# A change to a kernel

A Trainium2 kernel in raw Bass. Each change is traced through the code before it is run; then its result is given, and at the end why.

## The inputs

The reference program's inputs, by name, type and shape:

~~~text
x: float32 [8, 128, 512]
ctx_4096: float32 [8, 128, 512]
g_xattn: float32 [1]
g_ffn: float32 [1]
L0_ffn_gate_qweight: int32 [64, 1376]
L0_ffn_gate_scales: float32 [4, 1376]
L0_ffn_gate_qzeros: int32 [4, 172]
L0_ffn_gate_g_idx: int32 [512]
L0_ffn_up_qweight: int32 [64, 1376]
L0_ffn_up_scales: float32 [4, 1376]
L0_ffn_up_qzeros: int32 [4, 172]
L0_ffn_up_g_idx: int32 [512]
L0_ffn_down_qweight: int32 [172, 512]
L0_ffn_down_scales: float32 [10, 512]
L0_ffn_down_qzeros: int32 [10, 64]
L0_ffn_down_g_idx: int32 [1376]
~~~

## The kernel

This version passes the check below. Parts that the changes do not touch are left out, as marked.

~~~python
from contextlib import ExitStack
import concourse.bass as bass
from concourse import mybir
from concourse.alu_op_type import AluOpType as ALU
ACT = mybir.ActivationFunctionType
F32 = mybir.dt.float32
F16 = mybir.dt.float16
BF16 = mybir.dt.bfloat16
I32 = mybir.dt.int32
U8 = mybir.dt.uint8
AX_X = mybir.AxisListType.X
ABSMAX = bass.bass_isa.ReduceOp.absmax
P = 128
XBITS = 10
WBITS = 10
# ... lines 16 to 21 stand in the diff
    names = [f"d{n}" for n in range(len(ap.shape) - 1)]
    return ap.rearrange(f"p {' '.join(names)} -> p ({' '.join(names)})") if len(names) > 1 else ap
# ... lines 24 to 42 stand in the diff
    INTER = gate_q.shape[1]
    GI, GD = gate_s.shape[0], down_s.shape[0]
    KT = D // P
    NT = -(-INTER // P)
    NPAD = NT * P
    HALF = B * S // 2
    BH = HALF // S
    LASTK = INTER - (NT - 1) * P
    TABLE = 2 * NPAD + D
    SCALE = float(S) ** -0.5
    assert S == P and D == 512 and HALF == 512 and KT == 4 and NT == 11 and GD <= 32
    with ExitStack() as stack:
        def sb(name, shape, dt):
            return stack.enter_context(nc.sbuf_tensor(name, shape, dt))
        def sem(name):
            return stack.enter_context(nc.semaphore(name))
        EARLY = B * D + 4 * 2 * D
        shared = sb("shared", [P, EARLY + TABLE], F32)
        ctx_sb = shared[:, 0:B * D].rearrange("p (b d) -> p b d", b=B)
# ... lines 62 to 69 stand in the diff
        qw = sb("qw", [P, 2, NPAD], I32)
        qd = sb("qd", [P, NT, D], I32)
        wd = qd[:, :, :].bitcast(F16).rearrange("p i (a n) -> p i a n", a=2)
        w_hi = sb("w_hi", [P, NT, 2, KT * P], F16)
        w_lo = sb("w_lo", [P, NT, 2, KT * P], F16)
        table_s = sb("table_s", [P, TABLE], BF16)
        table_z = sb("table_z", [32, TABLE], BF16)
        ZW = (2 * INTER + D) // 8
        zq = sb("zq", [P, ZW], I32)
        z8 = sb("z8", [P, TABLE], U8)
        onehot = sb("onehot", [P, 2 * D + NPAD], BF16)
        work = sb("work", [P, 10 * D], F32)
# ... lines 82 to 88 stand in the diff
        ident = sb("ident", [P, P], F32)
        scale_flat = sb("scale_flat", [P, 2 * GI * INTER // P + GD * D // P], F32)
        lane = sb("lane", [P, 4], I32)
        pick = sb("pick", [P, 1], F32)
        half_pow = sb("half_pow", [P, 1], F32)
        gates = sb("gates", [P, 2], F32)
        tanhs = sb("tanhs", [P, 2], F32)
# ... lines 96 to 99 left out
        c_w = top2[:, 6:9]
        kappa = top2[:, 9:10]
        silu_scale = top2[:, 10:11]
        tau_a = top2[:, 11:12]
        tau = top2[:, 12:13]
        stats = sb("stats", [P, 2, B, 6], F32)
        mv = sb("mv", [P, 2, B, 2], F32)
        veps = sb("veps", [P, 2, B], F32)
        rstd = sb("rstd", [P, 2, B], F32)
# ... lines 109 to 123 stand in the diff
        qw_in, qd_in = sem("qw_in"), sem("qd_in")
        const_made, ident_made, rows_cleared = sem("const_made"), sem("ident_made"), sem("rows_cleared")
        lane_made = sem("lane_made")
        stats_made, mv_made, veps_made, rstd_made, shift_made = (sem(n) for n in ("stats_made", "mv_made", "veps_made", "rstd_made", "shift_made"))
        normed_made, query_made = sem("normed_made"), sem("query_made")
        turned, turned_copied = sem("turned"), sem("turned_copied")
        scored, max_made, bias_made, exp_made = sem("scored"), sem("max_made"), sem("bias_made"), sem("exp_made")
        inv_made, probs_made, valued, x2_made = sem("inv_made"), sem("probs_made"), sem("valued"), sem("x2_made")
        n_turned, n_hi_made, n_lo_made = sem("n_turned"), sem("n_hi_made"), sem("n_lo_made")
        part1_made, rest1_made, part2_made, part3_made = (sem(n) for n in ("part1_made", "rest1_made", "part2_made", "part3_made"))
        zeros_step, zeros_made = sem("zeros_step"), sem("zeros_made")
        idx_step, onehot_made = sem("idx_step"), sem("onehot_made")
# ... lines 136 to 151 stand in the diff
            a = GI * INTER // P
# ... lines 153 to 174 stand in the diff
                sp.dma_start(qd[0:8 * rows, i, :], src).then_inc(qd_in, 16)
            sp.wait_ge(part3_made, len(CHUNKS))
            sp.dma_start(idx_i[1], column(down_i, 0, INTER)).then_inc(idx_down_in, 16)
            with sp.Fori(0, B) as m:
                sp.wait_ge(out_formed, m + 1)
                sp.dma_start(out[bass.ds(m, 1)].rearrange("a s d -> (a s) d"), x_sb[:, bass.ds(m, 1), :].rearrange("p a d -> p (a d)")).then_inc(stored, 16)
            sp.wait_ge(stored, 16 * B)
        @block.gpsimd
        def _(pool):
# ... lines 184 to 191 left out
            pool.iota(lane[:, 0:1], pattern=[[0, 1]], base=0, channel_multiplier=1).then_inc(const_made, 1)
            pool.memset(half_pow[:, :], -0.5).then_inc(const_made, 1)
            def rstds(ln, b):
                n = mv_count[ln, b]
                pool.wait_ge(mv_made, n)
                pool.tensor_scalar(veps[:, ln, b:b + 1], mv[:, ln, b, 1:2], EPS, None, ALU.add).then_inc(veps_made, 1)
                pool.wait_ge(veps_made, n)
                pool.tensor_tensor(rstd[:, ln, b:b + 1], veps[:, ln, b:b + 1], half_pow[:, :], ALU.pow).then_inc(rstd_made, 1)
                pool.wait_ge(rstd_made, n)
# ... lines 201 to 250 stand in the diff
            def ln_stats(ln, b):
                n = mv_count[ln, b]
                if ln == 0:
                    dve.wait_ge(x_in[b], 16)
                else:
                    dve.wait_ge(x2_made, b + 1)
                dve.bn_stats(stats[:, ln, b, :], x_sb[:, b, :]).then_inc(stats_made, 1)
                dve.wait_ge(stats_made, n)
                dve.bn_aggr(mv[:, ln, b, :], stats[:, ln, b, :]).then_inc(mv_made, 1)
# ... lines 260 to 264 left out
            def normalise(b):
# ... lines 266 to 268 left out
                dve.tensor_scalar(probs[:, b % 2, :], probs[:, b % 2, :], smax[:, 3, b:b + 1], None, ALU.mult).then_inc(probs_made, 1)
            def residual(b):
                dve.wait_ge(valued, b + 1)
                if b == 0:
                    dve.wait_ge(tanh_made, 1)
                dve.wait_ge(query_made, b + 1)
                dve.scalar_tensor_tensor(out=x_sb[:, b, :], in0=value_ps, scalar=tanhs[:, 0:1], in1=x_sb[:, b, :],
# ... lines 276 to 282 stand in the diff
                dve.wait_ge(const_made, 3)
                dve.tensor_scalar(lane[:, 1:2], lane[:, 0:1], 31, None, ALU.bitwise_and).then_inc(lane_made, 1)
                dve.tensor_scalar(lane[:, 2:3], lane[:, 0:1], 7, 2, ALU.bitwise_and, ALU.logical_shift_left).then_inc(lane_made, 1)
                dve.memset(lane[:, 3:4], 15).then_inc(lane_made, 1)
                dve.wait_ge(lane_made, 3)
                dve.tensor_copy(pick[:, :], lane[:, 1:2]).then_inc(lane_made, 1)
            def own_tops():
                dve.wait_ge(flat_in, 48)
                a, bb = GI * INTER // P, 2 * GI * INTER // P
# ... lines 292 to 294 left out
            def scalars():
# ... lines 296 to 302 left out
                dve.tensor_scalar(c_w, inv2, 2.0 ** WBITS, None, ALU.mult).then_inc(scalars_made, 1)
                dve.tensor_scalar(kappa, inv2[:, 0:1], 2.0 ** KBITS, None, ALU.mult).then_inc(scalars_made, 1)
                dve.tensor_scalar(silu_scale, exp2[:, 0:1], 2.0 ** -(XBITS + WBITS), None, ALU.mult).then_inc(scalars_made, 1)
                dve.scalar_tensor_tensor(out=tau_a, in0=exp2[:, 0:1], scalar=2.0 ** -(XBITS + 2 * WBITS + KBITS), in1=exp2[:, 1:2],
                                         op0=ALU.mult, op1=ALU.mult).then_inc(scalar_step, 1)
                dve.wait_ge(scalar_step, 4)
# ... lines 309 to 319 stand in the diff
                two = z8[:, 0:2 * NPAD].rearrange("p (a n) -> p a n", a=2)[:, :, 0:INTER].rearrange("p a (b h) -> p a b h", h=2)
                one = z8[:, 2 * NPAD:TABLE].rearrange("p (b h) -> p b h", h=2)
                for h in range(2):
                    dve.tensor_scalar(two[0:GI, :, :, h], zb[0:GI, 0:INTER].rearrange("p (a b) -> p a b", a=2),
                                      4 * h, 15, ALU.logical_shift_right, ALU.bitwise_and).then_inc(zeros_step, 1)
                    dve.tensor_scalar(one[0:GD, :, h], zb[0:GD, INTER:INTER + D // 2],
                                      4 * h, 15, ALU.logical_shift_right, ALU.bitwise_and).then_inc(zeros_step, 1)
            def indices(part):
                groups = (GI, GD)[part]
                if part == 0:
                    dve.wait_ge(idx_in, 32)
                else:
                    dve.wait_ge(idx_down_in, 16)
                dve.tensor_scalar(idx_f[part], idx_i[part], 0.0, float(groups), ALU.is_lt, ALU.mult).then_inc(idx_step, 1)
                dve.wait_ge(idx_step, 3 * part + 1)
                dve.tensor_tensor(idx_f[part], idx_i[part], idx_f[part], ALU.add).then_inc(idx_step, 1)
                dve.wait_ge(idx_step, 3 * part + 2)
                dve.tensor_scalar(idx_f[part], idx_f[part], 0.0, float(groups - 1), ALU.max, ALU.min).then_inc(idx_step, 1)
            def onehots(part):
                dve.wait_ge(idx_step, 3 * part + 3)
                dve.wait_ge(lane_made, 4)
                if part == 0:
                    for tb in range(2):
                        dve.tensor_scalar(onehot[:, tb * D:(tb + 1) * D].rearrange("p (t h r) -> p t h r", t=KT, h=2),
                                          idx_f[0][:, tb * D:(tb + 1) * D].rearrange("p (r t h) -> p t h r", t=KT, h=2),
                                          pick[:, :], None, ALU.is_equal).then_inc(onehot_made, 1)
# ... lines 346 to 413 stand in the diff
                dve.wait_ge(down_ready, m + 1)
                row = flat(x_sb[:, at(m), :])
                dve.scalar_tensor_tensor(out=row, in0=flat(psum[:, at(m), :]), scalar=tau, in1=row,
                                         op0=ALU.mult, op1=ALU.add).then_inc(out_formed, 1)
        @block.scalar
        def _(act):
            def copies(b):
# ... lines 421 to 428 stand in the diff
                    act.wait_ge(turned, b - 1)
                act.activation(query[:, b % 2, :], x_sb[:, b, :], ACT.Identity, bias=shift[:, 0, b:b + 1],
                               scale=rstd[:, 0, b:b + 1]).then_inc(query_made, 1)
            def make_normed(b):
                act.wait_ge(shift_made, mv_count[1, b])
                if b >= 2:
                    act.wait_ge(n_turned, b - 1)
                act.activation(normed[:, b % 2, :].rearrange("p (t h r) -> p t h r", t=KT, h=2),
# ... lines 437 to 449 stand in the diff
                    act.activation(table_z[0:g, lo:hi], z8[0:g, lo:hi], ACT.Copy, bias=1.0).then_inc(zeros_made, 1)
            def exponentials(b):
                act.wait_ge(bias_made, b + 1)
                if b >= 2:
                    act.wait_ge(valued, b - 1)
                act.activation(probs[:, b % 2, :], score_ps, ACT.Exp, bias=smax[:, 1, b:b + 1], scale=SCALE,
# ... lines 456 to 470 stand in the diff
                if s + 1 < B:
                    copies(s + 1)
                if s + 2 < B:
# ... lines 474 to 609 stand in the diff
                    mm.then_inc(down_ready, 1)
_INS = ["x", "ctx_4096", "g_xattn", "g_ffn"] + [f"L0_ffn_{m}_{part}" for m in ("gate", "up", "down")
                                                 for part in ("qweight", "scales", "qzeros", "g_idx")]
_OUTS = [((8, 128, 512), "float32")]
# ... lines 614 to 630 left out
~~~

## The check

Each version is built for the chip and then run in the instruction-level simulator with its race detector on. The run must end, and the outputs must be finite and agree with the reference within bounds. A version can fail by a data race, a semaphore race, a deadlock, NaN or inf, wrong values, a read of memory that it has not written, or a refusal by the build. The simulator fills memory that was never written with NaN and refuses most reads of bytes that still belong to an earlier tile.

## Change 1, to the kernel above

~~~diff
--- before.py
+++ after.py
@@ -16,6 +16,7 @@
 KBITS = -33
 FLOOR = 2.0 ** -30
 EPS = 1e-5
+FIRST_MIXED = 6
 def at(start, size=1):
     return bass.ds(start, size)
 def flat(ap):
@@ -24,19 +25,20 @@
 def wait_if(eng, semaphore, value):
     if not isinstance(value, int) or value > 0:
         eng.wait_ge(semaphore, value)
-def run_first(eng, body):
-    body(0, 0)
-    body(1, 1)
-    with eng.Fori(1, 4) as j:
+def run_first(eng, tile, attention_step):
+    for i in range(5):
+        tile(i, i % 2)
+        attention_step(FIRST_MIXED + i)
+    with eng.Fori(0, 2) as j:
         for u in range(2):
-            body(2 * j + u, u)
-    for i in range(8, 11):
-        body(i, i % 2)
-def run_second(eng, body):
+            tile(2 * j + u + 5, 1 - u)
+    for i in range(9, 11):
+        tile(i, i % 2)
+def run_second(eng, tile):
     with eng.Fori(0, 5) as j:
         for u in range(2):
-            body(2 * j + u, u)
-    body(10, 0)
+            tile(2 * j + u, 1 - u)
+    tile(10, 1)
 def flamingo_gated_block(nc, x, ctx_in, g_xattn, g_ffn, gate_q, gate_s, gate_z, gate_i,
                          up_q, up_s, up_z, up_i, down_q, down_s, down_z, down_i, out):
     B, S, D = x.shape
@@ -62,8 +64,7 @@
         early = [shared[:, (B + 2 * n) * D:(B + 2 * n + 2) * D].rearrange("p (u d) -> p u d", u=2) for n in range(4)]
         query, ctxT, queryT, normed = early
         scale_rows = shared[:, EARLY:EARLY + TABLE]
-        hidden = shared[:, 0:NT * B * S].bitcast(F16).rearrange("p (a i m) -> p a i m", a=2, i=NT)
-        h_hi, h_lo = hidden[:, 0], hidden[:, 1]
+        hidden = shared[:, 0:NT * B * S].bitcast(F16).rearrange("p (h i a m) -> p h i a m", h=2, i=NT, a=2)
         x_sb = sb("x_sb", [P, B, D], F32)
         nT_hi = sb("nT_hi", [P, KT, B * S], F16)
         nT_lo = sb("nT_lo", [P, KT, B * S], F16)
@@ -82,7 +83,7 @@
         idx_i = [work[:, 0:2 * D].bitcast(I32), scale_rows[:, 0:INTER].bitcast(I32)]
         idx_f = [work[:, 2 * D:4 * D], scale_rows[:, INTER:2 * INTER]]
         w_f32 = work[:, 0:4 * D].rearrange("p (u n) -> p u n", u=2)
-        diff = work[:, 4 * D:6 * D]
+        diff = work[:, 4 * D:6 * D].rearrange("p (u n) -> p u n", u=2)
         silu = work[:, 6 * D:8 * D].rearrange("p (u n) -> p u n", u=2)
         h_f32 = work[:, 8 * D:10 * D].rearrange("p (u n) -> p u n", u=2)
         probs = sb("probs", [P, 2, P], F32)
@@ -109,15 +110,9 @@
         shift = sb("shift", [P, 2, B], F32)
         smax = sb("smax", [P, 4, B], F32)
         psum = stack.enter_context(nc.psum_tensor("psum", [P, 8, 512], F32))
-        ctxT_ps = [psum[:, 0], psum[:, 1]]
-        queryT_ps = [psum[:, 2], psum[:, 3]]
-        score_ps = psum[:, 4, 0:P]
-        value_ps = psum[:, 5]
-        nT_ps = [psum[:, 6], psum[:, 7]]
-        s_ps, z_ps = psum[:, 0:2], psum[:, 2:4]
-        gate_ps = [psum[:, 4], psum[:, 5]]
-        up_ps = [psum[:, 6], psum[:, 7]]
-        sd_ps, zd_ps = psum[:, 0], psum[:, 2]
+        ctxT_ps, queryT_ps, nT_ps = psum[:, 0], psum[:, 1], psum[:, 3]
+        score_ps, value_ps = psum[:, 2, 0:P], psum[:, 2]
+        gate_ps, up_ps, s_ps, z_ps = psum[:, 4], psum[:, 5], psum[:, 6], psum[:, 7]
         x_in = [sem(f"x_in{b}") for b in range(B)]
         ctx_loaded = [sem(f"ctx_loaded{b}") for b in range(B)]
         gates_in, flat_in, rows_in, zeros_in, idx_in, idx_down_in = (sem(n) for n in ("gates_in", "flat_in", "rows_in", "zeros_in", "idx_in", "idx_down_in"))
@@ -136,16 +131,22 @@
         qw_unpacked, qd_unpacked = sem("qw_unpacked"), sem("qd_unpacked")
         own_top, all_top, scalar_step, scalars_made, tanh_made = (sem(n) for n in ("own_top", "all_top", "scalar_step", "scalars_made", "tanh_made"))
         gathered, diff_made, w_formed, w_hi_made, w_lo_made = (sem(n) for n in ("gathered", "diff_made", "w_formed", "w_hi_made", "w_lo_made"))
-        acc_ready, silu_made, h_formed, h_hi_made, h_lo_made = (sem(n) for n in ("acc_ready", "silu_made", "h_formed", "h_hi_made", "h_lo_made"))
+        gate_ready, up_ready, silu_made, h_formed, h_hi_made, h_lo_made = (sem(n) for n in ("gate_ready", "up_ready", "silu_made", "h_formed", "h_hi_made", "h_lo_made"))
         down_ready, out_formed, stored = sem("down_ready"), sem("out_formed"), sem("stored")
         block = stack.enter_context(nc.Block())
         def column(vec, lo, n):
             return bass.AP(tensor=vec.tensor, offset=vec.offset + lo, ap=[[0, P], [1, n]])
-        CHUNKS = [(n, min(n + 6 * P, TABLE)) for n in range(0, TABLE, 6 * P)]
-        SPLIT_AT = 3
-        ln_order = [(0, 0), (0, 1), (0, 2)]
-        for s in range(B + 1):
-            ln_order += [(0, s + 3)] * (s + 3 < B) + [(1, s - 1)] * (s >= 1)
+        CHUNKS = [(0, 3 * P), (3 * P, 7 * P), (7 * P, NPAD), None]
+        SPLIT_AT = 1
+        def chunk(tile, c, lo_row=0):
+            if CHUNKS[c] is None:
+                return tile[lo_row:P, 2 * NPAD:TABLE]
+            lo, hi = CHUNKS[c]
+            return tile[lo_row:P, 0:2 * NPAD].rearrange("p (a n) -> p a n", a=2)[:, :, lo:hi]
+        STEPS = B + 3
+        ln_of_step = {s: [(1, s - 1)] * (1 <= s <= B) + [(0, s + 3)] * (s + 3 < B) for s in range(STEPS)}
+        ln_of_step[-1] = [(0, 0), (0, 1), (0, 2)]
+        ln_order = [key for s in range(-1, STEPS) for key in ln_of_step[s]]
         mv_count = {key: n + 1 for n, key in enumerate(ln_order)}
         @block.sync
         def _(sp):
@@ -153,22 +154,21 @@
             small = [(gates[:, 0:1], column(g_xattn, 0, 1), gates_in), (gates[:, 1:2], column(g_ffn, 0, 1), gates_in)]
             small += [(scale_flat[:, lo:hi], src.rearrange("g n -> (g n)").rearrange("(p c) -> p c", p=P), flat_in)
                       for lo, hi, src in ((0, a, gate_s), (a, 2 * a, up_s), (2 * a, 2 * a + GD * D // P, down_s))]
+            small += [(idx_i[0][:, 0:D], column(gate_i, 0, D), idx_in), (idx_i[0][:, D:2 * D], column(up_i, 0, D), idx_in)]
             for r in (0, 64, 96):
                 small += [(scale_rows[r:r + GI, 0:INTER], gate_s, rows_in), (scale_rows[r:r + GI, NPAD:NPAD + INTER], up_s, rows_in),
                           (scale_rows[r:r + GD, 2 * NPAD:TABLE], down_s, rows_in)]
+            small += [(zq[0:GI, 0:INTER // 8], gate_z, zeros_in), (zq[0:GI, INTER // 8:2 * INTER // 8], up_z, zeros_in),
+                      (zq[0:GD, 2 * INTER // 8:ZW], down_z, zeros_in)]
             small += [(qw[64 * h:64 * h + 64, tb, 0:INTER], src, qw_in)
                       for h in range(2) for tb, src in enumerate((gate_q, up_q))]
-            small += [(zq[0:GI, 0:INTER // 8], gate_z, zeros_in), (zq[0:GI, INTER // 8:2 * INTER // 8], up_z, zeros_in),
-                      (zq[0:GD, 2 * INTER // 8:ZW], down_z, zeros_in)]
-            small += [(idx_i[0][:, 0:D], column(gate_i, 0, D), idx_in), (idx_i[0][:, D:2 * D], column(up_i, 0, D), idx_in)]
             for b in range(B):
                 sp.dma_start(x_sb[:, b, :], x[b]).then_inc(x_in[b], 16)
                 sp.dma_start(ctx_sb[:, b, :], ctx_in[b]).then_inc(ctx_loaded[b], 16)
                 if b == 1:
                     sp.wait_ge(rows_cleared, 3)
-                for dst, src, landed in small[5 * (b - 1):5 * b] if 1 <= b < B - 1 else []:
+                for dst, src, landed in small[8 * (b - 1):8 * b] if b else []:
                     sp.dma_start(dst, src).then_inc(landed, 16)
-            assert len(small) <= 5 * (B - 2)
             for i in range(NT):
                 rows = min(P, INTER - i * P) // 8
                 src = bass.AP(tensor=down_q.tensor, offset=down_q.offset + 16 * i * D, ap=[[D, rows], [0, 8], [1, D]])
@@ -201,50 +201,51 @@
                 pool.tensor_scalar(shift[:, ln, b:b + 1], mv[:, ln, b, 0:1], rstd[:, ln, b:b + 1], -1.0,
                                    ALU.mult, ALU.mult).then_inc(shift_made, 1)
             def rest1(c):
-                lo, hi = CHUNKS[c]
                 pool.wait_ge(part1_made, c + 1)
-                pool.tensor_tensor(scale_rows[64:P, lo:hi], scale_rows[64:P, lo:hi], table_s[64:P, lo:hi], ALU.subtract).then_inc(rest1_made, 1)
+                pool.tensor_tensor(chunk(scale_rows, c, 64), chunk(scale_rows, c, 64), chunk(table_s, c, 64), ALU.subtract).then_inc(rest1_made, 1)
                 pool.wait_ge(rest1_made, c + 1)
             def rest2(c):
-                lo, hi = CHUNKS[c]
                 pool.wait_ge(part2_made, c + 1)
-                pool.tensor_tensor(table_s[96:P, lo:hi], scale_rows[96:P, lo:hi], table_s[96:P, lo:hi], ALU.subtract).then_inc(part3_made, 1)
+                pool.tensor_tensor(chunk(table_s, c, 96), chunk(scale_rows, c, 96), chunk(table_s, c, 96), ALU.subtract).then_inc(part3_made, 1)
                 pool.wait_ge(part3_made, c + 1)
-            pool.wait_ge(const_made, 3)
-            for n, (ln, b) in enumerate(ln_order):
-                rstds(ln, b)
-                if n == 5:
+            def low_w_gate_up(i, u):
+                pool.wait_ge(w_hi_made, i + 1)
+                pool.tensor_tensor(flat(w_lo[:, at(i), :, :]), w_f32[:, u, :], flat(w_hi[:, at(i), :, :]), ALU.subtract).then_inc(w_lo_made, 1)
+            def low_w_down(i, u):
+                pool.wait_ge(w_hi_made, NT + i + 1)
+                pool.tensor_tensor(flat(wd[:, at(i), 1]), w_f32[:, u, 0:D], flat(wd[:, at(i), 0]), ALU.subtract).then_inc(w_lo_made, 1)
+            def low_h(half, i, u):
+                pool.wait_ge(h_hi_made, half * NT + i + 1)
+                pool.tensor_tensor(flat(hidden[:, half, at(i), 1, :]), h_f32[:, u, :], flat(hidden[:, half, at(i), 0, :]),
+                                   ALU.subtract).then_inc(h_lo_made, 1)
+            def attention_step(s):
+                for ln, b in ln_of_step[s]:
+                    rstds(ln, b)
+                if s == 1:
                     pool.wait_ge(own_top, 3)
                     pool.partition_all_reduce(top[:, 3:6], top[:, 0:3], P, ABSMAX).then_inc(all_top, 1)
-                c = b + 1 - SPLIT_AT
-                if ln == 1 and 0 <= c <= len(CHUNKS):
-                    pool.wait_ge(shift_made, n + 1)
+                c = s - SPLIT_AT
+                if 0 <= c <= len(CHUNKS):
+                    pool.wait_ge(shift_made, mv_count[ln_of_step[s][-1]])
+                    if s > FIRST_MIXED - 1:
+                        pool.wait_ge(w_lo_made, s - FIRST_MIXED + 3)
                     if c >= 1:
                         rest2(c - 1)
                     if c < len(CHUNKS):
                         rest1(c)
-            def low_w_gate_up(i, u):
-                pool.wait_ge(w_hi_made, i + 1)
-                pool.tensor_tensor(w_lo[:, at(i), :, :].rearrange("p a t n -> p (a t n)"), w_f32[:, u, :],
-                                   w_hi[:, at(i), :, :].rearrange("p a t n -> p (a t n)"), ALU.subtract).then_inc(w_lo_made, 1)
-            def low_w_down(i, u):
-                pool.wait_ge(w_hi_made, NT + i + 1)
-                pool.tensor_tensor(flat(wd[:, at(i), 1]), w_f32[:, u, 0:D], flat(wd[:, at(i), 0]), ALU.subtract).then_inc(w_lo_made, 1)
-            def low_h(half, i, u):
-                n = half * NT + i
-                pool.wait_ge(h_hi_made, n + 1)
-                pool.tensor_tensor(flat(h_lo[:, at(i), half * HALF:(half + 1) * HALF]), h_f32[:, u, :],
-                                   flat(h_hi[:, at(i), half * HALF:(half + 1) * HALF]), ALU.subtract).then_inc(h_lo_made, 1)
             def first_half(i, u):
                 if not isinstance(i, int) or i + 2 < NT:
                     low_w_gate_up(i + 2, u)
                 low_h(0, i, u)
             def second_half(i, u):
-                low_w_down(i, u ^ 1)
-                low_h(1, i, u ^ 1)
-            low_w_gate_up(0, 0)
-            low_w_gate_up(1, 1)
-            run_first(pool, first_half)
+                low_w_down(i, u)
+                low_h(1, i, u)
+            pool.wait_ge(const_made, 3)
+            for s in range(-1, FIRST_MIXED):
+                attention_step(s)
+            for i in range(2):
+                low_w_gate_up(i, i)
+            run_first(pool, first_half, attention_step)
             run_second(pool, second_half)
         @block.vector
         def _(dve):
@@ -276,7 +277,7 @@
                                          op0=ALU.mult, op1=ALU.add).then_inc(x2_made, 1)
             def n_low(b):
                 dve.wait_ge(n_hi_made, b + 1)
-                dve.scalar_tensor_tensor(out=nT_lo[:, :, b * S:(b + 1) * S], in0=nT_ps[b % 2].rearrange("p (t m) -> p t m", t=KT),
+                dve.scalar_tensor_tensor(out=nT_lo[:, :, b * S:(b + 1) * S], in0=nT_ps.rearrange("p (t m) -> p t m", t=KT),
                                          scalar=2.0 ** XBITS, in1=nT_hi[:, :, b * S:(b + 1) * S],
                                          op0=ALU.mult, op1=ALU.subtract).then_inc(n_lo_made, 1)
             def lanes():
@@ -309,11 +310,12 @@
                 dve.wait_ge(tanh_made, 1)
                 dve.scalar_tensor_tensor(out=tau, in0=tau_a, scalar=exp2[:, 2:3], in1=tanhs[:, 1:2],
                                          op0=ALU.mult, op1=ALU.mult).then_inc(scalars_made, 1)
-            def unpack_gate_up():
+            def unpack_gate_up(part):
+                lo, hi = ((0, 3 * P), (3 * P, NPAD))[part]
                 dve.wait_ge(qw_in, 64)
                 dve.wait_ge(rows_cleared, 3)
-                dve.tensor_scalar(qw[0:64, :, :], qw[0:64, :, :], 0x0F0F0F0F, None, ALU.bitwise_and).then_inc(qw_unpacked, 1)
-                dve.tensor_scalar(qw[64:P, :, :], qw[64:P, :, :], 4, 0x0F0F0F0F, ALU.logical_shift_right, ALU.bitwise_and).then_inc(qw_unpacked, 1)
+                dve.tensor_scalar(qw[0:64, :, lo:hi], qw[0:64, :, lo:hi], 0x0F0F0F0F, None, ALU.bitwise_and).then_inc(qw_unpacked, 1)
+                dve.tensor_scalar(qw[64:P, :, lo:hi], qw[64:P, :, lo:hi], 4, 0x0F0F0F0F, ALU.logical_shift_right, ALU.bitwise_and).then_inc(qw_unpacked, 1)
             def zeros():
                 dve.wait_ge(zeros_in, 48)
                 zb = zq[:, :].bitcast(U8)
@@ -346,68 +348,72 @@
                 else:
                     dve.memset(onehot[:, 2 * D + INTER:2 * D + NPAD], 0.0).then_inc(onehot_made, 1)
                     dve.tensor_scalar(onehot[:, 2 * D:2 * D + INTER], idx_f[1], pick[:, :], None, ALU.is_equal).then_inc(onehot_made, 1)
-            extras = {0: [lanes], 1: [own_tops], 3: [scalars, unpack_gate_up], 5: [zeros], 7: [lambda: indices(0)], 8: [lambda: onehots(0)]}
-            for b in range(3):
-                ln_stats(0, b)
-            for s in range(B + 3):
-                if s >= 3:
+            def dequant_gate_up(i, u, tb):
+                if isinstance(i, int) and i < 2:
+                    dve.wait_ge(qw_unpacked, 2)
+                    dve.wait_ge(scalars_made, 4)
+                    dve.wait_ge(onehot_made, 2)
+                elif isinstance(i, int) and i == 3:
+                    dve.wait_ge(qw_unpacked, 4)
+                n = 2 * i + tb
+                dve.wait_ge(gathered, n + 1)
+                wait_if(dve, w_formed, n - 1)
+                dve.tensor_tensor(diff[:, tb, :].rearrange("p (t n) -> p t n", t=KT),
+                                  qw[:, tb, :].bitcast(U8).rearrange("p (n t) -> p t n", t=KT)[:, :, at(i * P, P)],
+                                  z_ps.rearrange("p (t n) -> p t n", t=KT), ALU.subtract).then_inc(diff_made, 1)
+                dve.wait_ge(diff_made, n + 1)
+                wait_if(dve, w_lo_made, i - 1)
+                dve.scalar_tensor_tensor(out=w_f32[:, u, tb * D:(tb + 1) * D], in0=diff[:, tb, :], scalar=c_w[:, tb:tb + 1],
+                                         in1=s_ps, op0=ALU.mult, op1=ALU.mult).then_inc(w_formed, 1)
+            def dequant_down(i, u):
+                dve.wait_ge(gathered, 2 * NT + i + 1)
+                dve.wait_ge(w_formed, 2 * NT + i)
+                dve.tensor_tensor(diff[:, 0, :], flat(qd[:, at(i), :]), z_ps, ALU.subtract).then_inc(diff_made, 1)
+                dve.wait_ge(diff_made, 2 * NT + i + 1)
+                dve.wait_ge(w_lo_made, NT + i - 1)
+                dve.scalar_tensor_tensor(out=w_f32[:, u, 0:D], in0=diff[:, 0, :], scalar=c_w[:, 2:3], in1=s_ps,
+                                         op0=ALU.mult, op1=ALU.mult).then_inc(w_formed, 1)
+            def form_hidden(n, u):
+                dve.wait_ge(up_ready, n + 1)
+                dve.wait_ge(silu_made, n + 1)
+                wait_if(dve, h_lo_made, n - 1)
+                dve.scalar_tensor_tensor(out=h_f32[:, u, :], in0=silu[:, u, :], scalar=kappa, in1=up_ps,
+                                         op0=ALU.mult, op1=ALU.mult).then_inc(h_formed, 1)
+            before = {0: [lanes], 1: [own_tops, lambda: indices(0)], 2: [lambda: onehots(0), scalars], 3: [zeros, lambda: unpack_gate_up(0)],
+                      4: [lambda: dequant_gate_up(0, 0, 0)], 5: [lambda: dequant_gate_up(1, 1, 0)]}
+            after = {4: [lambda: dequant_gate_up(0, 0, 1)], 5: [lambda: dequant_gate_up(1, 1, 1)], 6: [lambda: unpack_gate_up(1)],
+                     9: [lambda: indices(1)], 10: [lambda: onehots(1)]}
+            def attention_step(s):
+                if 1 <= s <= B:
+                    residual(s - 1)
+                if s >= 3 and s != FIRST_MIXED:
                     n_low(s - 3)
-                if s + 3 < B:
-                    ln_stats(0, s + 3)
-                for piece in extras.get(s, []):
+                for ln, b in ln_of_step[s]:
+                    ln_stats(ln, b)
+                for piece in before.get(s, []):
                     piece()
-                if s < B:
+                if 0 <= s < B:
                     score_max(s)
                     normalise(s)
-                if 1 <= s <= B:
-                    residual(s - 1)
-                    ln_stats(1, s - 1)
-            def dequant_gate_up(i, u):
-                dve.wait_ge(gathered, i + 1)
-                wait_if(dve, w_formed, 2 * i)
-                for tb in range(2):
-                    nib = qw[:, tb, :].bitcast(U8)
-                    dve.tensor_tensor(diff[:, tb * D:(tb + 1) * D].rearrange("p (t n) -> p t n", t=KT),
-                                      nib.rearrange("p (n t) -> p t n", t=KT)[:, :, at(i * P, P)], z_ps[:, tb, :].rearrange("p (t n) -> p t n", t=KT),
-                                      ALU.subtract).then_inc(diff_made, 1)
-                for tb in range(2):
-                    dve.wait_ge(diff_made, 2 * i + tb + 1)
-                    wait_if(dve, w_lo_made, i - 1)
-                    dve.scalar_tensor_tensor(out=w_f32[:, u, tb * D:(tb + 1) * D], in0=diff[:, tb * D:(tb + 1) * D], scalar=c_w[:, tb:tb + 1],
-                                             in1=s_ps[:, tb, :], op0=ALU.mult, op1=ALU.mult).then_inc(w_formed, 1)
-            def dequant_down(i, u):
-                dve.wait_ge(gathered, NT + i + 1)
-                dve.wait_ge(w_formed, 2 * NT + i)
-                dve.tensor_tensor(diff[:, 0:D], flat(qd[:, at(i), :]), zd_ps, ALU.subtract).then_inc(diff_made, 1)
-                dve.wait_ge(diff_made, 2 * NT + i + 1)
-                dve.wait_ge(w_lo_made, NT + i - 1)
-                dve.scalar_tensor_tensor(out=w_f32[:, u, 0:D], in0=diff[:, 0:D], scalar=c_w[:, 2:3], in1=sd_ps,
-                                         op0=ALU.mult, op1=ALU.mult).then_inc(w_formed, 1)
-            def form_hidden(n, u):
-                dve.wait_ge(silu_made, n + 1)
-                wait_if(dve, h_lo_made, n - 1)
-                dve.scalar_tensor_tensor(out=h_f32[:, u, :], in0=silu[:, u, :], scalar=kappa, in1=up_ps[u],
-                                         op0=ALU.mult, op1=ALU.mult).then_inc(h_formed, 1)
+                for piece in after.get(s, []):
+                    piece()
             def first_half(i, u):
                 if not isinstance(i, int) or i + 2 < NT:
-                    dequant_gate_up(i + 2, u)
-                if isinstance(i, int) and i == 0:
-                    indices(1)
-                if isinstance(i, int) and i == 1:
-                    onehots(1)
-                    dve.wait_ge(onehot_made, 4)
+                    dequant_gate_up(i + 2, u, 0)
+                    dequant_gate_up(i + 2, u, 1)
+                if isinstance(i, int) and i == NT - 2:
+                    dve.wait_ge(qd_in, 16 * NT)
+                    dve.tensor_scalar(qd[:, :, :], qd[:, :, :], lane[:, 2:3], lane[:, 3:4], ALU.logical_shift_right,
+                                      ALU.bitwise_and).then_inc(qd_unpacked, 1)
                 form_hidden(i, u)
             def second_half(i, u):
-                dequant_down(i, u ^ 1)
-                form_hidden(NT + i, u ^ 1)
-            dve.wait_ge(qw_unpacked, 2)
-            dve.wait_ge(scalars_made, 4)
-            dve.wait_ge(onehot_made, 2)
-            dequant_gate_up(0, 0)
-            dequant_gate_up(1, 1)
-            run_first(dve, first_half)
-            dve.wait_ge(qd_in, 16 * NT)
-            dve.tensor_scalar(qd[:, :, :], qd[:, :, :], lane[:, 2:3], lane[:, 3:4], ALU.logical_shift_right, ALU.bitwise_and).then_inc(qd_unpacked, 1)
+                dequant_down(i, u)
+                form_hidden(NT + i, u)
+            attention_step(-1)
+            for s in range(FIRST_MIXED):
+                attention_step(s)
+            n_low(FIRST_MIXED - 3)
+            run_first(dve, first_half, attention_step)
             dve.wait_ge(qd_unpacked, 1)
             run_second(dve, second_half)
             with dve.Fori(0, B) as m:
@@ -421,8 +427,8 @@
                 act.wait_ge(turned, b + 1)
                 if b >= 2:
                     act.wait_ge(scored, b - 1)
-                act.activation(ctxT[:, b % 2, :], ctxT_ps[b % 2], ACT.Copy).then_inc(turned_copied, 1)
-                act.activation(queryT[:, b % 2, :], queryT_ps[b % 2], ACT.Copy).then_inc(turned_copied, 1)
+                act.activation(ctxT[:, b % 2, :], ctxT_ps, ACT.Copy).then_inc(turned_copied, 1)
+                act.activation(queryT[:, b % 2, :], queryT_ps, ACT.Copy).then_inc(turned_copied, 1)
             def make_query(b):
                 act.wait_ge(shift_made, mv_count[0, b])
                 if b >= 2:
@@ -437,13 +443,11 @@
                                x_sb[:, b, :].rearrange("p (r t h) -> p t h r", t=KT, h=2), ACT.Identity,
                                bias=shift[:, 1, b:b + 1], scale=rstd[:, 1, b:b + 1]).then_inc(normed_made, 1)
             def part1(c):
-                lo, hi = CHUNKS[c]
                 act.wait_ge(rows_in, 16 * 9)
-                act.activation(table_s[:, lo:hi], scale_rows[:, lo:hi], ACT.Copy).then_inc(part1_made, 1)
+                act.activation(chunk(table_s, c), chunk(scale_rows, c), ACT.Copy).then_inc(part1_made, 1)
             def part2(c):
-                lo, hi = CHUNKS[c]
                 act.wait_ge(rest1_made, c + 1)
-                act.activation(table_s[64:P, lo:hi], scale_rows[64:P, lo:hi], ACT.Copy).then_inc(part2_made, 1)
+                act.activation(chunk(table_s, c, 64), chunk(scale_rows, c, 64), ACT.Copy).then_inc(part2_made, 1)
             def zero_rows():
                 act.wait_ge(zeros_step, 4)
                 for lo, hi, g in ((0, INTER, GI), (NPAD, NPAD + INTER, GI), (2 * NPAD, TABLE, GD)):
@@ -456,15 +460,23 @@
                                accum_out=smax[:, 2, b:b + 1]).then_inc(exp_made, 1)
             def n_high(b):
                 act.wait_ge(n_turned, b + 1)
-                act.activation(nT_hi[:, :, b * S:(b + 1) * S], nT_ps[b % 2].rearrange("p (t m) -> p t m", t=KT),
+                act.activation(nT_hi[:, :, b * S:(b + 1) * S], nT_ps.rearrange("p (t m) -> p t m", t=KT),
                                ACT.Copy, scale=2.0 ** XBITS).then_inc(n_hi_made, 1)
-            make_query(0)
-            make_query(1)
-            copies(0)
-            act.wait_ge(gates_in, 32)
-            act.activation(tanhs[:, :], gates[:, :], ACT.Tanh).then_inc(tanh_made, 1)
-            for s in range(B + 3):
-                if s >= 3:
+            def high_w_gate_up(i, u):
+                act.wait_ge(w_formed, 2 * i + 2)
+                act.activation(flat(w_hi[:, at(i), :, :]), w_f32[:, u, :], ACT.Copy).then_inc(w_hi_made, 1)
+            def high_w_down(i, u):
+                act.wait_ge(w_formed, 2 * NT + i + 1)
+                act.activation(flat(wd[:, at(i), 0]), w_f32[:, u, 0:D], ACT.Copy).then_inc(w_hi_made, 1)
+            def gate_silu(n, u):
+                act.wait_ge(gate_ready, n + 1)
+                wait_if(act, h_formed, n - 1)
+                act.activation(silu[:, u, :], gate_ps, ACT.Silu, scale=silu_scale).then_inc(silu_made, 1)
+            def high_h(half, i, u):
+                act.wait_ge(h_formed, half * NT + i + 1)
+                act.activation(flat(hidden[:, half, at(i), 0, :]), h_f32[:, u, :], ACT.Copy).then_inc(h_hi_made, 1)
+            def attention_step(s):
+                if s >= 3 and s != FIRST_MIXED:
                     n_high(s - 3)
                 if 2 <= s < B + 2:
                     make_normed(s - 2)
@@ -474,136 +486,140 @@
                     make_query(s + 2)
                 if s < B:
                     exponentials(s)
+                if s == 5:
+                    high_w_gate_up(0, 0)
                 if 0 < s - SPLIT_AT <= len(CHUNKS):
                     part2(s - SPLIT_AT - 1)
                 if 0 <= s - SPLIT_AT < len(CHUNKS):
                     part1(s - SPLIT_AT)
-                if s == 7:
+                if s == 3:
                     zero_rows()
-            def high_w_gate_up(i, u):
-                act.wait_ge(w_formed, 2 * i + 2)
-                act.activation(w_hi[:, at(i), :, :].rearrange("p a t n -> p (a t n)"), w_f32[:, u, :], ACT.Copy).then_inc(w_hi_made, 1)
-            def high_w_down(i, u):
-                act.wait_ge(w_formed, 2 * NT + i + 1)
-                act.activation(flat(wd[:, at(i), 0]), w_f32[:, u, 0:D], ACT.Copy).then_inc(w_hi_made, 1)
-            def gate_silu(n, u):
-                act.wait_ge(acc_ready, n + 1)
-                wait_if(act, h_formed, n - 1)
-                act.activation(silu[:, u, :], gate_ps[u], ACT.Silu, scale=silu_scale).then_inc(silu_made, 1)
-            def high_h(half, i, u):
-                act.wait_ge(h_formed, half * NT + i + 1)
-                act.activation(flat(h_hi[:, at(i), half * HALF:(half + 1) * HALF]), h_f32[:, u, :], ACT.Copy).then_inc(h_hi_made, 1)
             def first_half(i, u):
+                gate_silu(i, u)
                 if not isinstance(i, int) or i + 2 < NT:
                     high_w_gate_up(i + 2, u)
-                gate_silu(i, u)
                 high_h(0, i, u)
             def second_half(i, u):
-                high_w_down(i, u ^ 1)
-                gate_silu(NT + i, u ^ 1)
-                high_h(1, i, u ^ 1)
-            high_w_gate_up(0, 0)
+                high_w_down(i, u)
+                gate_silu(NT + i, u)
+                high_h(1, i, u)
+            make_query(0)
+            make_query(1)
+            copies(0)
+            act.wait_ge(gates_in, 32)
+            act.activation(tanhs[:, :], gates[:, :], ACT.Tanh).then_inc(tanh_made, 1)
+            for s in range(FIRST_MIXED):
+                attention_step(s)
+            n_high(FIRST_MIXED - 3)
             high_w_gate_up(1, 1)
-            act.wait_ge(scalars_made, 4)
-            run_first(act, first_half)
+            run_first(act, first_half, attention_step)
             run_second(act, second_half)
         @block.tensor
         def _(pe):
             def turn(b):
                 pe.wait_ge(ctx_loaded[b], 16)
-                if b >= 2:
-                    pe.wait_ge(turned_copied, 2 * (b - 1))
+                if b >= 1:
+                    pe.wait_ge(turned_copied, 2 * b)
                 for t in range(KT):
-                    pe.transpose(ctxT_ps[b % 2][:, t * P:(t + 1) * P], ctx_sb[:, b, t * P:(t + 1) * P], ident[:, :])
+                    pe.transpose(ctxT_ps[:, t * P:(t + 1) * P], ctx_sb[:, b, t * P:(t + 1) * P], ident[:, :])
                 pe.wait_ge(query_made, b + 1)
                 for t in range(KT):
-                    mm = pe.transpose(queryT_ps[b % 2][:, t * P:(t + 1) * P], query[:, b % 2, t * P:(t + 1) * P], ident[:, :])
+                    mm = pe.transpose(queryT_ps[:, t * P:(t + 1) * P], query[:, b % 2, t * P:(t + 1) * P], ident[:, :])
                 mm.then_inc(turned, 1)
             def scores(b):
                 pe.wait_ge(turned_copied, 2 * (b + 1))
                 if b:
-                    pe.wait_ge(exp_made, b)
+                    pe.wait_ge(x2_made, b)
                 for t in range(KT):
                     mm = pe.matmul(score_ps, queryT[:, b % 2, t * P:(t + 1) * P], ctxT[:, b % 2, t * P:(t + 1) * P],
                                    start=(t == 0), stop=(t == KT - 1))
                 mm.then_inc(scored, 1)
             def values(b):
                 pe.wait_ge(probs_made, b + 1)
-                if b:
-                    pe.wait_ge(x2_made, b)
                 pe.matmul(value_ps, probs[:, b % 2, :], ctx_sb[:, b, :], start=True, stop=True).then_inc(valued, 1)
             def turn_normed(b):
                 pe.wait_ge(normed_made, b + 1)
-                if b >= 2:
-                    pe.wait_ge(n_lo_made, b - 1)
+                if b >= 1:
+                    pe.wait_ge(n_lo_made, b)
                 for t in range(KT):
-                    mm = pe.transpose(nT_ps[b % 2][:, t * P:(t + 1) * P], normed[:, b % 2, t * P:(t + 1) * P], ident[:, :])
+                    mm = pe.transpose(nT_ps[:, t * P:(t + 1) * P], normed[:, b % 2, t * P:(t + 1) * P], ident[:, :])
                 mm.then_inc(n_turned, 1)
-            pe.wait_ge(ident_made, 2)
-            turn(0)
-            for s in range(B + 2):
+            def gather_gate_up(i, tb):
+                if isinstance(i, int) and tb == 0:
+                    pe.wait_ge(part3_made, 1 if i < 3 else 2 if i < 6 else 3)
+                    if i == 0:
+                        pe.wait_ge(zeros_made, 3)
+                        pe.wait_ge(onehot_made, 2)
+                wait_if(pe, w_formed, 2 * i + tb)
+                scale_cols = table_s[:, at(i * P + tb * NPAD, P)]
+                zero_cols = table_z[:, at(i * P + tb * NPAD, P)]
+                for t in range(KT):
+                    k = slice(tb * D + t * P, tb * D + (t + 1) * P)
+                    pe.matmul(s_ps[:, t * P:(t + 1) * P], onehot[:, k], scale_cols, start=True, stop=True)
+                    mm = pe.matmul(z_ps[:, t * P:(t + 1) * P], onehot[0:32, k], zero_cols, start=True, stop=True)
+                mm.then_inc(gathered, 1)
+            def gather_down(i):
+                pe.wait_ge(w_formed, 2 * NT + i)
+                k = at(i * P + 2 * D, P)
+                pe.matmul(s_ps, onehot[:, k], table_s[:, 2 * NPAD:TABLE], start=True, stop=True)
+                pe.matmul(z_ps, onehot[0:32, k], table_z[:, 2 * NPAD:TABLE], start=True, stop=True).then_inc(gathered, 1)
+            def project(half, i, tb):
+                n = half * NT + i
+                if tb == 0:
+                    if half == 0:
+                        pe.wait_ge(w_lo_made, i + 1)
+                    wait_if(pe, silu_made, n)
+                else:
+                    wait_if(pe, h_formed, n)
+                acc, tok = (gate_ps, up_ps)[tb], slice(half * HALF, (half + 1) * HALF)
+                for t in range(KT):
+                    hi = flat(w_hi[:, at(i), tb, t * P:(t + 1) * P])
+                    lo = flat(w_lo[:, at(i), tb, t * P:(t + 1) * P])
+                    pe.matmul(acc, hi, nT_hi[:, t, tok], start=(t == 0), stop=False)
+                    pe.matmul(acc, hi, nT_lo[:, t, tok], start=False, stop=False)
+                    mm = pe.matmul(acc, lo, nT_hi[:, t, tok], start=False, stop=(t == KT - 1))
+                mm.then_inc((gate_ready, up_ready)[tb], 1)
+            def attention_step(s):
+                if s in (4, 5):
+                    gather_gate_up(s - 4, 0)
+                if 1 <= s <= B:
+                    values(s - 1)
                 if s + 1 < B:
                     turn(s + 1)
                 if s < B:
                     scores(s)
-                if 1 <= s <= B:
-                    values(s - 1)
-                if s >= 2:
+                if 2 <= s < B + 2:
                     turn_normed(s - 2)
-            def gather_gate_up(i):
-                wait_if(pe, w_formed, 2 * i)
+                if s in (4, 5):
+                    gather_gate_up(s - 4, 1)
+            def first_half(i, u):
                 for tb in range(2):
-                    scale_cols = table_s[:, at(i * P + tb * NPAD, P)]
-                    zero_cols = table_z[:, at(i * P + tb * NPAD, P)]
-                    for t in range(KT):
-                        k = slice(tb * D + t * P, tb * D + (t + 1) * P)
-                        pe.matmul(s_ps[:, tb, t * P:(t + 1) * P], onehot[:, k], scale_cols, start=True, stop=True)
-                        mm = pe.matmul(z_ps[:, tb, t * P:(t + 1) * P], onehot[0:32, k], zero_cols, start=True, stop=True)
-                mm.then_inc(gathered, 1)
-            def gather_down(i):
-                pe.wait_ge(w_formed, 2 * NT + i)
-                k = at(i * P + 2 * D, P)
-                pe.matmul(sd_ps, onehot[:, k], table_s[:, 2 * NPAD:TABLE], start=True, stop=True)
-                pe.matmul(zd_ps, onehot[0:32, k], table_z[:, 2 * NPAD:TABLE], start=True, stop=True).then_inc(gathered, 1)
-            def gate_up(half, i, u):
-                n = half * NT + i
-                if half == 0:
-                    pe.wait_ge(w_lo_made, i + 1)
-                wait_if(pe, h_formed, n - 1)
-                tok = slice(half * HALF, (half + 1) * HALF)
-                for tb, acc in enumerate((gate_ps[u], up_ps[u])):
-                    for t in range(KT):
-                        hi = flat(w_hi[:, at(i), tb, t * P:(t + 1) * P])
-                        lo = flat(w_lo[:, at(i), tb, t * P:(t + 1) * P])
-                        pe.matmul(acc, hi, nT_hi[:, t, tok], start=(t == 0), stop=False)
-                        pe.matmul(acc, hi, nT_lo[:, t, tok], start=False, stop=False)
-                        mm = pe.matmul(acc, lo, nT_hi[:, t, tok], start=False, stop=(t == KT - 1))
-                mm.then_inc(acc_ready, 1)
-            def first_half(i, u):
-                if not isinstance(i, int) or i + 2 < NT:
-                    gather_gate_up(i + 2)
-                gate_up(0, i, u)
+                    if not isinstance(i, int) or i + 2 < NT:
+                        gather_gate_up(i + 2, tb)
+                    if isinstance(i, int) and i + tb == 0:
+                        pe.wait_ge(n_lo_made, BH)
+                    project(0, i, tb)
             def second_half(i, u):
-                pe.wait_ge(onehot_made, 4)
                 gather_down(i)
-                gate_up(1, i, u ^ 1)
-            pe.wait_ge(onehot_made, 2)
+                project(1, i, 0)
+                project(1, i, 1)
+            pe.wait_ge(ident_made, 2)
+            turn(0)
+            for s in range(FIRST_MIXED):
+                attention_step(s)
+            run_first(pe, first_half, attention_step)
             pe.wait_ge(part3_made, len(CHUNKS))
-            pe.wait_ge(zeros_made, 3)
-            pe.wait_ge(turned_copied, 2 * B)
-            gather_gate_up(0)
-            gather_gate_up(1)
+            pe.wait_ge(onehot_made, 4)
             pe.wait_ge(n_lo_made, B)
-            run_first(pe, first_half)
             run_second(pe, second_half)
             pe.wait_ge(w_lo_made, 2 * NT)
             for half in range(2):
                 pe.wait_ge(h_lo_made, (half + 1) * NT)
-                with pe.Fori(half * BH, (half + 1) * BH) as m:
-                    acc = flat(psum[:, at(m), :])
+                with pe.Fori(0, BH) as m:
+                    acc = flat(psum[:, at(m + half * BH), :])
                     for i in range(NT):
-                        hi = flat(h_hi[:, i:i + 1, at(m * P, P)])
-                        lo = flat(h_lo[:, i:i + 1, at(m * P, P)])
+                        hi = flat(hidden[:, half, i:i + 1, 0, at(m * P, P)])
+                        lo = flat(hidden[:, half, i:i + 1, 1, at(m * P, P)])
                         pe.matmul(acc, hi, wd[:, i, 0], start=(i == 0), stop=False)
                         pe.matmul(acc, hi, wd[:, i, 1], start=False, stop=False)
                         mm = pe.matmul(acc, lo, wd[:, i, 0], start=False, stop=(i == NT - 1))
~~~

### Trace

1. Hunks, with B=8, NT=11, NPAD=1408, EARLY=8192 floats.
- `run_first`: tiles 0–4 alternate with attention steps 6–10, tiles 5–8 loop, 9–10 follow; `run_second` passes u flipped.
- `hidden` becomes (half, tile, hi/lo, 512).
- `diff` splits per `tb`.
- PSUM: ctxT bank 0, queryT 1, score and value 2, nT 3, gate 4, up 5, s 6, z 7.
- `acc_ready` becomes `gate_ready` and `up_ready`; four CHUNKS; new `ln_order`.
- SP: `small` reordered, eight per b.
- Pool, DVE, ACT, PE: each gains `attention_step`; unpack, gather, dequant and project split; several waits moved or removed.
- Down loop re-indexed.

2. SP. `small` holds 2+3+2+9+3+4 = 23 entries. Slices 0:8, 8:16, 16:24 at b=1..3 issue all, after `rows_cleared` 3. The waits `idx_in` 32, `rows_in` 144, `zeros_in` 48 and `qw_in` 64 are full counts.

3. Parity. Loop tiles `2j+u+5` with `1-u` give 5→1, 6→0, 7→1, 8→0; then 9→1, 10→0. Second half: i=0→1 (n=11), i=10→1 (n=21). Slots alternate throughout, so `h_lo_made n-1`, `h_formed n-1` and `w_lo_made i-1` each name the slot's previous reader. For `dequant_down(0,1)`, `w_lo_made` 10 is `low_w_gate_up(9,1)`.

4. mv counts: (0,0..3)=1..4, (1,0)=5, (0,4)=6, up to (1,3)=11, (0,7)=12, (1,4..7)=13..16. DVE `ln_stats` and Pool `rstds` both walk `ln_of_step`, so their counts agree. Pool's chunk branch runs for s=1..5 only, where the list is non-empty; its `w_lo_made` wait is never emitted.

5. Bank 2, now shared. Can `values(b)` overwrite scores still being read? It waits `probs_made` b+1, raised by the multiply on `probs`, which `exponentials(b)` writes; the waits inside `normalise` and `score_max` are left out. `scores(b)` waits `x2_made` b, raised by `residual(b-1)`, the reader of `value_ps`. That also replaces the removed `exp_made` wait: `x2_made` b follows `valued` b, which follows `probs_made` b.

6. Banks 0, 1, 3. `turn(b)` waits `turned_copied` 2b, both copies of b-1. `turn_normed(b)` waits `n_lo_made` b, and `n_low` waits `n_hi_made`, so ACT and DVE never read bank 3 together. `n_high` and `n_low` run b=0,1,2 at s=3..5, b=3 explicitly, skip s=6, then b=4..7 at s=7..10: eight each. Tile 0 waits `n_lo_made` 4 for tokens 0:512; the second half waits 8.

7. Banks 4–7. `project(.,.,0)` waits `silu_made` n and `project(.,.,1)` waits `h_formed` n, the readers of banks 4 and 5. Gather n=2i+tb waits `w_formed` n, which follows `diff_made` n, freeing banks 6 and 7. Gathers run (0,0),(0,1),(1,0)…(10,1), giving `gathered` 22; `dequant_down(0)` waits 23. `diff[tb]` waits `w_formed` n-1, its reader two back. Each DVE instruction keeps one PSUM tensor input, and the gather matmuls are single start/stop groups.

8. Chunks. Columns 0:384 serve tiles 0–2, 384:896 tiles 3–6, 896:1408 tiles 7–10. Integer gathers wait `part3_made` 1 (i<3), 2 (i=3..5), 3 (i=6). Gather 6 stands in tile 4, before the loop that gathers 7–10, so chunk 2 is covered. Chunk 3 is waited before `run_second`. Concurrent chunk writes touch other columns than those being gathered. The `idx_i[1]` DMA waits `part3_made` 4, after every `scale_rows` reader.

9. Unpack. Part 0 covers int32 columns 0:384, tiles 0–2, waited at i<2. Part 1 is issued after DVE step 6; `dequant_gate_up(3,…)` in tile 1 follows and waits 4. The `qd` unpack at tile 9 follows `lane_made` 4 (waited in `onehots`), and `qd_unpacked` 1 still guards `dequant_down`.

10. `w_f32` over `idx_i[0]` and `idx_f[0]`. The first write waits `onehot_made` 2, which follows `idx_step` 3. ACT's removed `scalars_made` wait: `high_w_gate_up(0,0)` waits `w_formed` 2, raised after DVE waited `scalars_made` 4, and precedes `gate_silu(0)`.

11. `hidden` over live buffers. Does an early tile overwrite context still in use? Tile (half,i) spans floats 5632·half + 512·i. Half 0, i<8, is `ctx_sb[i]`. `high_h(0,i)` follows `h_formed` i+1, which follows `up_ready` i+1. Before tile 0, PE has issued `values(0..4)` and `turn(0..6)`; tile 4 follows step 9, and `values(7)` is at step 8. The Trainium skill, "PSUM — Partial Sum Buffer", states that matmuls start and complete in program order, so `up_ready` covers those reads. Tiles 8–9 overlay `query` and tile 10 `ctxT[0]`, last read by `turn(7)` and `scores(6)`, both at step 6. Half 1 reaches `scale_rows` and `idx_f[1]`; PE waits `part3_made` 4 and `onehot_made` 4 before producing any `up_ready` of that half.

12. Progress, steps 1–5. Pool step 1 needs `own_top` (DVE step 1) and `part1(0)` (end of ACT step 1); ACT step 2 needs shifts 5 and 6, made earlier in Pool step 1. PE step 4 opens with gather (0,0): `part3_made` 1 from Pool step 2, `zeros_made` from ACT step 3, `onehot_made` from DVE step 2. None of them waits on PE step 4. Gather (0,1) needs `w_formed` 1, made in DVE step 4 after `residual(3)`, and `values(3)` precedes it. Gather (1,0) needs `w_formed` 2 from the end of DVE step 4. `rest2(3)` needs `part2(3)` in ACT step 5, after `high_w_gate_up(0,0)`, already satisfied.

13. Progress, mixed part. Tile 0: `w_lo_made` 1 comes after Pool step 5; `n_lo_made` 4 needs `turn_normed(3)` in PE step 5. Step 6: `turn(7)` needs `query_made` 8 from ACT step 5; `make_normed(4)` needs shift 13 from Pool step 5. Step 7: `make_normed(5)` needs shift 14, Pool step 6, behind Pool tile 0 (`w_hi_made` 3, `h_hi_made` 1, both ACT tile 0). Steps 8 and 9 repeat this with shifts 15 and 16. `indices(1)` at step 9 needs only the SP DMA. Every wait points to the same or an earlier slot, with no cycle.

14. Down projection. Bank m+4·half holds batch m+4·half, from tokens m·128 of that half. Banks 0–1 were released at `scores(7)` (`turned_copied` 16). Bank 3 is released by `n_lo_made` 8, which descends from `x2_made` 8 through `ln_stats(1,7)`, releasing bank 2 too. Banks 4–7 follow `h_lo_made` 22 and `w_lo_made` 22.

15. Weighing. SBUF tensors keep their sizes, one semaphore is added, and no race, cycle or wrong index turned up in the printed lines. The riskiest new access is `high_h(0,i)` writing over `ctx_sb[i]` while attention still runs, closed by `dve.wait_ge(up_ready, n + 1)` together with PE order. Next is shared bank 2, closed by `pe.wait_ge(x2_made, b)` and `pe.wait_ge(probs_made, b + 1)`. The version is expected to pass.

Verdict before the run: it passes the check (chance of passing: 77 in 100).

### Result

The version failed with a data race.

~~~text
RaceCondition: Serialization hazard (Pool instruction with Q7 core 4 reading SBUF partitions 64-79 then Pool instruction with Q7 core 0 reading SBUF partitions 64-79): the earlier instruction is Pool instruction #33 and engine Pool is only synchronized with Pool instructions through #31 when the current instruction issues; two Q7 cores both reading, or both writing, the same 16 SBUF partitions at the same time can corrupt data and hang the Pool engine (seen on trn2 hardware). Make the Pool engine wait for the earlier instruction's completion before it issues the current one.
Earlier instruction:
I-178 :  PL PartitionAllReduce wait:S[own_top]>=3 out=[dt.float32@top_set+3:[[8, 128], [1, 3]]] in=[dt.float32@top_set:[[8, 128], [1, 3]]] isa_opcode=240 verify=True op_name=PartitionAllReduce _channels=128 _reduce_op=ReduceOp.absmax  update:S[all_top]++1
Current instruction:
I-181 :  PL TensorTensor wait:S[part1_made]>=1 out=[dt.float32@shared_set+745472:[[11520, 64], [1408, 2], [1, 384]]] in=[dt.float32@shared_set+745472:[[11520, 64], [1408, 2], [1, 384]], dt.bfloat16@table_s_set+212992:[[3328, 64], [1408, 2], [1, 384]]] op=AluOpType.subtract  update:S[rest1_made]++1
~~~

## Trying a fix

The message pairs Pool #33, the `partition_all_reduce` on 128 partitions, with the first `rest1(0)` subtract on 64 partitions from 64. Pool is synchronized only through #31. Cores count from an operand's start: core 4 serves partitions 64-79 in the reduce, core 0 in `rest1(0)`. Pool step 1 issues the reduce after its `rstds`; the following `shift_made` 6 wait covers only shifts issued before it, and `part1_made` 1 is ACT's. `SPLIT_AT = 1` with `if s == 1:` set this off; formerly the reduce stood at n == 5 and chunk 0 at (1,2), with waited `rstds` between. Pool must await `all_top` 1; directly behind the reduce, it covers every successor. Other `rest1` and `rest2` calls already follow a wait covering the preceding Pool work.

~~~diff
--- before.py
+++ after.py
@@ -225,4 +225,5 @@
                     pool.wait_ge(own_top, 3)
                     pool.partition_all_reduce(top[:, 3:6], top[:, 0:3], P, ABSMAX).then_inc(all_top, 1)
+                    pool.wait_ge(all_top, 1)
                 c = s - SPLIT_AT
                 if 0 <= c <= len(CHUNKS):
~~~

The reduce alone raises `all_top`, once, so waiting for 1 proves its completion before `rest1(0)` issues. No count or allocation changes. No cycle arises: the reduce needs `own_top` 3 from DVE step 1, and `rest1(0)` already stood behind it in Pool order. The remaining risk is a second fault hidden by this early stop, in the shared banks, the `hidden` overlay or the mixed loop; recounting these showed none, so a pass is likely. Chance of passing: 85 in 100.

The patched version passed the check.

The pass confirms that `pool.wait_ge(all_top, 1)` is enough for the printed pair, and the check found no second fault behind it; the patched version was not run on a chip. The wait cures the fault, because the reduce must complete before `rest1(0)` issues. It gives up only the overlap of the reduce with the Pool work behind it, and the earlier chunk schedule stays. The printed code shows no other place to mend.

## Why change 1 failed

The rule comes from the message: two Q7 cores may not both read, or both write, the same 16 partitions at once, even where the instructions share no tensor. The Trainium skill, "GPSIMD Engine Reference", agrees that consecutive Pool instructions are no barrier.

Before the change, `pool.wait_ge(shift_made, n + 1)` asked for 10 at n = 9, a count raised by a Pool instruction issued after the reduce. The message reports corruption and hangs seen on trn2 (this kernel was not run on a chip).

The trace in hindsight. No step examined the Pool neighbours of the `partition_all_reduce`. Step 4 passed the spot with "Pool's chunk branch runs for s=1..5 only", and step 12 with "Pool step 1 needs `own_top` (DVE step 1) and `part1(0)`". The first checked counts and the second progress; neither checked order between Pool instructions.

The printed code gave the hint. `rest1` and `rest2` each end by waiting on their own completion, and each chunk branch opens with a wait on Pool's own `shift_made`. Step 4's counts give 6 for that wait at s = 1, the shift of (0,4), which is issued before the reduce.

Step 15's "no race … turned up" and its ranking of the riskiest access missed this pair. Steps 4 and 12 hold in what they state, and the patched version, which adds one wait, passed.

To carry over. When a change reorders Pool instructions in raw Bass, compare the start partitions of their operands. Two instructions with different starts, such as 0 and 64, in either order, can put different Q7 cores on the same 16 partitions. Where both read or both write those partitions, check that a wait covers the earlier one's completion before the later one issues, even where the two share no tensor or other Pool instructions stand between them.
